# A change to a kernel

A Trainium2 kernel in raw Bass. Each change is traced through the code before it is run; then its result is given, and at the end why.

## The inputs

From the reference program:

~~~python
kernel_name = 'mk_adj_ffn_d1_adj_r2_2bd576'
~~~

The reference program's inputs, by name, type and shape:

~~~text
x: float32 [2048, 256]
adj: float32 [2048, 2048]
L0_gnn_Wq: float32 [256, 2048]
L0_gnn_Wk: float32 [256, 2048]
L0_gnn_Wv: float32 [256, 2048]
L0_gnn_Wout: float32 [2048, 256]
L0_ffn_gate_w: float32 [256, 8]
L0_ffn_gate_b: float32 [8]
L0_ffn_w1: float32 [8, 256, 1024]
L0_ffn_b1: float32 [8, 1024]
L0_ffn_w2: float32 [8, 1024, 256]
L0_ffn_b2: float32 [8, 256]
~~~

## The kernel

This version passes the check below. Parts that the changes do not touch are left out, as marked.

~~~python
from contextlib import ExitStack
import concourse.bass as bass
from concourse import mybir
ALU = mybir.AluOpType
ACT = mybir.ActivationFunctionType
F32 = mybir.dt.float32
F16 = mybir.dt.float16
U32 = mybir.dt.uint32
P = 128
BANK = 512
HALF = 1024
W_SCALE = 64.0
K_SCALE = 0.25
Q_SCALE = 0.125
MASKED = -1.0e30
MAX_FLOOR = -1.0e6
TINY = 1.0e-30
EPS = 1e-5
SCORE_BANKS_FREE = 2
PT_BANKS = 2
PT_SLOTS = 4
BIAS_SLOTS = 2
OUT_BANKS = 2
PROJ_AHEAD = 8
STAGES = 8
def graph_attention_moe(nc, x, adj, wq, wk, wv, wout, gate_w, gate_b, w1, b1, w2, b2, out, bias_dram):
    N, D = x.shape
    H = wq.shape[1] // D
    E, _, F = w1.shape
    TOP = 2
    DC = D // P
    NT = N // P
    C = N // (N // H)
    RB = N // H
    FC = F // P
    EQ = 4
    NE = 2 * EQ * TOP
    TOK = 512
    NQ = N // TOK
    GROUPS = N // BANK
    assert H == 8 and C == H and RB == 256 and DC == 2 and GROUPS == 4 and NT == 16
    with ExitStack() as ctx:
        def sb(name, shape, dt):
            return ctx.enter_context(nc.sbuf_tensor(name, shape, dt))
        def sem(name):
            return ctx.enter_context(nc.semaphore(name))
# ... lines 47 to 57 left out
        vT_hi = sb("vT_hi", [P, 2, DC, RB], F16)
        vT_lo = sb("vT_lo", [P, 2, DC, RB], F16)
# ... lines 60 to 70 left out
        x_norm = sb("x_norm", [P, 2, D], F32)
# ... lines 72 to 85 left out
        rowsum = sb("rowsum", [P, 2], F32)
        sum_ok = sb("sum_ok", [P, 2], F32)
        rinv = sb("rinv", [P, 2], F32)
# ... lines 89 to 101 left out
        EW = TOP * DC * F
# ... lines 103 to 110 left out
        psum = ctx.enter_context(nc.psum_tensor("psum", [P, 8, BANK], F32))
# ... lines 112 to 114 left out
        def bank(b):
            return psum[:, b]
# ... lines 117 to 131 left out
        wo_split = sem("wo_split")
        proj_ready = sem("proj_ready")
        proj_hi_ready = sem("proj_hi_ready")
        proj_split = sem("proj_split")
        scores_ready = sem("scores_ready")
        logits_ready = sem("logits_ready")
        negmax_ready = sem("negmax_ready")
        probs_ready = sem("probs_ready")
# ... lines 140 to 144 left out
        norm_steps = sem("norm_steps")
        rows_added = sem("rows_added")
# ... lines 147 to 176 left out
        x_rows = x.rearrange("(t p) d -> p t d", p=P)
        x_pos = x.rearrange("(s p c) d -> s p c d", s=2, p=P)
        out_pos = out.rearrange("(s p c) d -> s p c d", s=2, p=P)
        adj_pos = adj.rearrange("(s p c) m -> c s p m", s=2, p=P)
        rows_pos = [rows[:].rearrange("p (c s) d -> p s c d", s=2)[:, s] for s in range(2)]
        PC = 2 * RB
        pieces = [(w, b * PC, PC) for b in range(N // PC) for w in (wk, wv, wq)]
        pieces.insert(2, (wout, 0, DC))
        pieces += [(wout, j, min(4, H * DC - j)) for j in range(DC, H * DC, 4)]
        NW = len(pieces)
        NWO = sum(w is wout for w, _, _ in pieces)
        def stage_of(i):
            return i if i < STAGES else i % (STAGES // 2)
        def piece(i):
            w, at, n = pieces[i]
            if w is wout:
                src = wout[at * P:(at + n) * P, :].rearrange("(j p) d -> p j d", p=P)
                st = stage[stage_of(i)][:, 0:n * D].rearrange("p (j d) -> p j d", j=n)
                return src, st, wo_hi[:, at:at + n], wo_lo[:, at:at + n]
            m = (wk, wv, wq).index(w)
            src = w[:, at:at + n].rearrange("(k p) m -> p k m", p=P)
            st = stage[stage_of(i)].rearrange("p (k m) -> p k m", k=DC)
            return src, st, w_hi[:, m, :, at:at + n], w_lo[:, m, :, at:at + n]
        def piece_loaded(i):
            return stage_loaded[stage_of(i)], 16 * sum(stage_of(j) == stage_of(i) for j in range(i + 1))
        def piece_split(i):
            same = sum((w is wout) == (pieces[i][0] is wout) for w, _, _ in pieces[:i + 1])
            return (wo_split if pieces[i][0] is wout else w_split), same
        QF, QJ = F // EQ, FC // EQ
        def expert_piece(i, picked=None):
            e, quarter, second = i // (2 * EQ), i % (2 * EQ) // 2, i % 2
            st = stage[i // 2][:, (i % 2) * BANK:(i % 2 + 1) * BANK]
            src = None
            if second:
                st = st.rearrange("p (j d) -> p j d", j=QJ)
# ... lines 212 to 221 left out
        def expert_split(n, second):
            return 2 * (n // QJ) + 1 + second
        def own_wait(engine):
            engine.sem_inc(waited, 1)
        def by_position(tile):
            return tile.rearrange("p (c r) -> p c r", c=C)
        def by_column(tile):
            return tile.rearrange("p (r c) -> p c r", c=C)
        block = ctx.enter_context(nc.Block())
        @block.sync
        def _(sp):
            def load_rows(h):
                src = x_rows[:, 2 * h:2 * h + 2] if isinstance(h, int) else x_rows[:, bass.ds(2 * h, 2)]
                sp.dma_start(x_raw[:], src).then_inc(x_loaded, 16)
            load_rows(0)
            for i in range(NW):
# ... lines 238 to 240 left out
                src, st, _, _ = piece(i)
                sp.dma_start(st, src).then_inc(piece_loaded(i)[0], 16)
                if i == STAGES - 1:
                    for t in range(2):
# ... lines 245 to 262 left out
            def load_bias(h):
                with sp.Fori(0, NT // 2) as c:
                    for k in range(2):
                        sp.wait_ge(negmax_ready, NT * h + 2 * c + k + 1)
                        own_wait(sp)
                        sp.dma_start(bias[:, k], bias_dram[2 * c + k]).then_inc(bias_loaded[k], 16)
# ... lines 269 to 275 left out
            sp.wait_ge(pT_ready, 4 * H * NT)
            sp.wait_ge(logits_ready, 2 * H * NT + 2)
            picked = [sp.value_load(top_i[0:1, e:e + 1], min_val=0, max_val=E - 1) for e in range(TOP)]
            for i in range(NE):
                src, st, _, _ = expert_piece(i, picked)
                sp.dma_start(st, src).then_inc(e_loaded[i], 16)
                if i == 0:
                    for e in range(TOP):
# ... lines 284 to 298 left out
        def _(pool):
# ... lines 300 to 304 left out
            nc.gpsimd.affine_select(out=ident[:], in_=ident[:], compare_op=ALU.not_equal, fill=1.0, base=0,
                                    pattern=[[-1, P]], channel_multiplier=1).then_inc(consts_made, 1)
            def power(cols, base):
                pool.wait_ge(ln_steps, base + 1)
                nc.gpsimd.tensor_tensor(ln_r[:, cols], ln_v[:, cols], minus_half[:, cols], ALU.pow).then_inc(ln_steps, 1)
            power(slice(0, 2), 0)
            with pool.Fori(0, NT // 2) as c:
# ... lines 312 to 315 left out
            with pool.Fori(1, H) as h:
                power(slice(0, 2), 6 * h)
            def second_norm(pair, k, added):
                t = 2 * pair + k
                power(slice(k, k + 1), 6 * H + 6 * t)
                if added:
                    pool.wait_ge(x_normed, 2 * H + 1 + t)
                    own_wait(pool)
                    tile = x2_norm[:, t] if isinstance(t, int) else x2_norm[:, bass.ds(t, 1)].rearrange("p a d -> p (a d)")
                    nc.gpsimd.tensor_tensor(x2_sum[:], x2_sum[:], tile, ALU.add).then_inc(x2_summed, 1)
            with pool.Fori(0, NT // 2 - 1) as pair:
                for k in range(2):
                    second_norm(pair, k, True)
            for k in range(2):
                second_norm(NT // 2 - 1, k, k == 0)
            pool.wait_ge(b2_all_ready, 1)
            for t in range(NT):
                nc.gpsimd.tensor_tensor(rows[:, t], rows[:, t], b2_all[:], ALU.add).then_inc(b2_added, 1)
        PROJ = 4 * C
        def projected(c, k2, n):
            src = bank(3 * k2 + n if n < 3 else OUT0 + k2).rearrange("p (k n) -> p k n", k=2)
            cols = bass.ds(c * RB, RB)
            t = bass.ds(2 * c, 2)
            if n == 0:
                return src, kT_hi[:, :, cols], kT_lo[:, :, cols], K_SCALE / W_SCALE
            if n == 1:
                return src, vT_hi[:, k2], vT_lo[:, k2], 1.0 / W_SCALE
            if n == 2:
                return src, qT_hi[:, :, cols], qT_lo[:, :, cols], Q_SCALE / W_SCALE
            return src, vo[:, t, 0], vo[:, t, 1], 1.0 / W_SCALE
        def interleaved(split, project_out, after_pair=None):
            i = 4
            for pair in range(C // 2):
                for n in range(8):
                    project_out(pair, n)
                    if n % 2 == 1 and i < min(NW, 4 + 3 * (pair + 1) + (n // 2 if pair == 3 else 0)):
                        split(i)
                        i += 1
# ... lines 354 to 359 left out
        def _(pe):
            def three(o, a_hi, a_lo, b_hi, b_lo, first, last):
                nc.tensor.matmul(o, a_hi, b_hi, start=first, stop=False)
                nc.tensor.matmul(o, a_hi, b_lo, start=False, stop=False)
                return nc.tensor.matmul(o, a_lo, b_hi, start=False, stop=last)
            def transpose_rows(b, two_tiles, normed, hold=False):
                pe.wait_ge(x_normed, normed)
                for tt in range(2):
                    for k in range(DC):
                        mm = nc.tensor.transpose(bank(b)[:, k * RB + tt * P:k * RB + tt * P + P],
                                                 two_tiles[:, tt, k * P:(k + 1) * P], ident[:])
                mm.then_inc(xT_ready, 1)
            def project(h, pair, k2):
                base = h * PROJ + pair * 8
                c = 2 * pair + k2
                for n in range(3):
                    b = 3 * k2 + n
                    pe.wait_ge(w_split, 3 * pair + n + 1)
                    pe.wait_ge(proj_split, base + 4 * k2 + n + 1)
                    for d in range(DC):
                        for k in range(DC):
                            cols = bass.ds(c * RB + d * P, P)
                            mm = three(bank(b)[:, d * RB:(d + 1) * RB], w_hi[:, n, k, cols], w_lo[:, n, k, cols],
                                       xT_hi[:, k], xT_lo[:, k], k == 0, k == DC - 1)
                    mm.then_inc(proj_ready, 1)
                pe.wait_ge(rows_added, h * NT + OUT_BANKS)
                pe.wait_ge(proj_split, base + 4 * k2 + 4)
                pe.wait_ge(proj_split, base + 4 * k2 + 2 + PROJ_AHEAD)
                pe.wait_ge(wo_split, 1)
                for s in range(2):
                    for d in range(DC):
                        wr = bass.ds(h * DC + d, 1)
                        mm = three(bank(OUT0 + k2)[:, s * D:(s + 1) * D],
                                   vT_hi[:, k2, d, s * P:(s + 1) * P], vT_lo[:, k2, d, s * P:(s + 1) * P],
                                   wo_hi[:, wr, :], wo_lo[:, wr, :], d == 0, d == DC - 1)
                mm.then_inc(proj_ready, 1)
            def scores(g, unit2, s):
                if g % 2 == 0:
                    pe.wait_ge(logits_ready, unit2 + g // 2 + 1)
                q = bass.ds(s * P, P) if not isinstance(s, int) else slice(s * P, (s + 1) * P)
                for k in range(DC):
                    mm = three(bank(g), qT_hi[:, k, q], qT_lo[:, k, q],
                               kT_hi[:, k, g * BANK:(g + 1) * BANK], kT_lo[:, k, g * BANK:(g + 1) * BANK],
                               k == 0, k == DC - 1)
                if g % 2 == 1:
                    mm.then_inc(scores_ready, 1)
            def transpose_probs(g, par, group):
                pe.wait_ge(pT_split, group + 1)
                for b in range(4):
                    mm = nc.tensor.transpose(bank(PT0 + g % 2)[:, b * P:(b + 1) * P],
                                             logits[:, par, g * BANK + b * P:g * BANK + (b + 1) * P], ident[:])
                mm.then_inc(pT_ready, 1)
            def weigh(g, par, group):
                pe.wait_ge(pT_split, group + 1 + PT_BANKS)
                for b in range(4):
                    t = 4 * g + b
                    sl = slice(b * P, (b + 1) * P)
                    nc.tensor.matmul(bank(OUT0 + par), pT_hi[:, g, sl], vo[:, t].rearrange("p a d -> p (a d)"),
                                     start=(t == 0), stop=False)
                    mm = nc.tensor.matmul(bank(OUT0 + par)[:, D:2 * D], pT_lo[:, g, sl], vo[:, t, 0],
                                          start=False, stop=(t == NT - 1))
                mm.then_inc(pT_used, 1)
            pe.wait_ge(consts_made, 5)
            transpose_rows(0, x_norm, 2)
            def head(h, last):
                u2, g4, ub = h * (2 * NT), h * (4 * NT), h * NT
                pe.wait_ge(logits_ready, u2 + SCORE_BANKS_FREE)
                pe.wait_ge(pT_split, g4 + PT_BANKS)
                pe.wait_ge(xT_split, h + 1)
                own_wait(pe)
                with pe.Fori(0, C // 2) as pair:
                    for k2 in range(2):
                        project(h, pair, k2)
                pe.wait_ge(proj_split, h * PROJ + PROJ - 3 + PROJ_AHEAD)
                for s in range(2):
                    for g in range(GROUPS):
                        scores(g, u2 + 2 * s, s)
                pe.wait_ge(proj_split, h * PROJ + PROJ + PROJ_AHEAD)
                pe.wait_ge(probs_ready, ub + 1)
                for g in range(2):
                    transpose_probs(g, 0, g4 + g)
                with pe.Fori(1, NT // 2) as pair:
                    i = 2 * pair
                    for k2 in range(2):
                        for g in range(GROUPS):
                            scores(g, u2 + 2 * i + 2 * k2, i + k2)
                            group = g4 + 4 * i + (4 * k2 + g - 8)
                            if g < 2:
                                transpose_probs(g + 2, k2, group + 2)
                            else:
                                if g == 2:
                                    pe.wait_ge(probs_ready, ub + i + k2)
                                transpose_probs(g - 2, 1 - k2, group + 2)
                            if g == 0:
                                pe.wait_ge(rows_added, ub + i + (k2 - 1))
                            weigh(g, k2, group)
                at = g4 + 4 * (NT - 2)
                transpose_probs(2, 0, at + 2)
                transpose_probs(3, 0, at + 3)
                pe.wait_ge(rows_added, ub + NT - 1)
                for g in range(3):
                    weigh(g, 0, at + g)
                pe.wait_ge(probs_ready, ub + NT)
                transpose_probs(0, 1, at + 4)
                weigh(3, 0, at + 3)
                transpose_probs(1, 1, at + 5)
                pe.wait_ge(rows_added, ub + NT)
                weigh(0, 1, at + 4)
                pe.wait_ge(logits_ready, u2 + 2 * NT + SCORE_BANKS_FREE)
                if last:
                    x2_group(0)
                else:
                    transpose_rows(0, x_norm, 2 * h + 4)
                transpose_probs(2, 1, at + 6)
                weigh(1, 1, at + 5)
                if last:
                    x2_group(1)
                transpose_probs(3, 1, at + 7)
                weigh(2, 1, at + 6)
                if last:
                    x2_group(2)
                    x2_group(3)
                else:
                    pe.wait_ge(wo_split, NWO)
                weigh(3, 1, at + 7)
            def x2_group(g):
                if g >= 6:
                    pe.wait_ge(xT_split, H + g - 5)
                transpose_rows(g % 6, x2_norm[:, 2 * g:2 * g + 2], 2 * H + 2 * g + 2)
            with pe.Fori(0, H - 1) as h:
                head(h, False)
            head(H - 1, True)
            pe.wait_ge(pT_split, 4 * H * NT + PT_BANKS)
            for g in range(4, 7):
                x2_group(g)
            pe.wait_ge(rows_added, H * NT + OUT_BANKS - 1)
            pe.wait_ge(x2_summed, NT - 1)
            pe.wait_ge(x_normed, 2 * H + NT)
# ... lines 498 to 501 left out
            mm.then_inc(pooled_ready, 1)
            pe.wait_ge(rows_added, H * NT + OUT_BANKS)
            pe.wait_ge(gate_loaded, 32)
            pe.wait_ge(gate_steps, 1)
# ... lines 506 to 512 left out
            NH = TOP * FC
            def hidden(q, n):
                e, j = divmod(n, FC)
                tok = bass.ds(q * TOK, TOK)
                pe.wait_ge(e_split, expert_split(n, False))
                pe.wait_ge(gelu_ready, q * NH + n + 1)
                for k in range(DC):
                    mm = three(bank(n % 2), w1_hi[:, e, k, j * P:(j + 1) * P], w1_lo[:, e, k, j * P:(j + 1) * P],
                               x2T_hi[:, k, tok], x2T_lo[:, k, tok], k == 0, k == DC - 1)
                mm.then_inc(hid_ready, 1)
            def outputs(q, m):
# ... lines 524 to 534 left out
                mm.then_inc(hid_used, 1)
            def quarter(q, first, last):
                for n in range(1, NH + 1):
                    if n < NH:
                        hidden(q, n)
                    elif not last:
                        hidden(q + 1, 0)
                    if first and n == 1:
                        pe.wait_ge(weights_bcast, 1)
                        pe.wait_ge(b2_steps, 2)
                        nc.tensor.matmul(bank(6)[:, D:2 * D], ones[0:1, :], b2_mix[:, 1],
                                         start=True, stop=True).then_inc(b2_ready, 1)
                    outputs(q, n - 1)
# ... lines 548 to 556 left out
        def _(act):
            def copy_xT(b, dst, ready):
                act.wait_ge(xT_ready, ready)
                nc.scalar.activation(dst, bank(b).rearrange("p (k n) -> p k n", k=DC), ACT.Copy).then_inc(xT_hi_ready, 1)
            def copy_proj(base, c, n):
                k2 = n // 4
                act.wait_ge(proj_ready, base + n + 1)
                src, dst, _, scale = projected(c, k2, n % 4)
                nc.scalar.activation(dst, src, ACT.Copy, scale=scale).then_inc(proj_hi_ready, 1)
            def exp_row(par, unit):
                act.wait_ge(negmax_ready, unit + 1 + BIAS_SLOTS)
                nc.scalar.activation(logits[:, par], logits[:, par], ACT.Exp, bias=negmax[:, par:par + 1],
                                     scale=1.0, accum_out=rowsum[:, par:par + 1]).then_inc(probs_ready, 1)
            def copy_pT(g, group):
                act.wait_ge(pT_used, group + 1)
                act.wait_ge(pT_ready, group + 1)
                nc.scalar.activation(pT_hi[:, g], bank(PT0 + g % 2), ACT.Copy).then_inc(pT_hi_ready, 1)
            def copy_out(par, unit, group_end):
                act.wait_ge(pT_used, group_end + PT_SLOTS)
                act.wait_ge(rows_added, unit + 1)
                nc.scalar.activation(out_lo[:, par], bank(OUT0 + par)[:, D:2 * D], ACT.Copy).then_inc(out_lo_ready, 1)
            def split_hi(i):
                _, st, hi, _ = piece(i)
                act.wait_ge(*piece_loaded(i))
                nc.scalar.activation(hi, st, ACT.Copy, scale=W_SCALE).then_inc(w_hi_ready, 1)
            def expert_hi(i):
                _, st, hi, _ = expert_piece(i)
                act.wait_ge(e_loaded[i], 16)
                scale = wts_all[:, i // (2 * EQ):i // (2 * EQ) + 1] if i % 2 else W_SCALE
                nc.scalar.activation(hi, st, ACT.Copy, scale=scale).then_inc(e_hi_ready, 1)
# ... lines 587 to 589 left out
            act.sem_inc(pT_used, PT_SLOTS)
            act.sem_inc(rows_added, OUT_BANKS)
            act.sem_inc(proj_split, PROJ_AHEAD)
            def head(h, first, last):
                g4, ub = h * (4 * NT), h * NT
                if first:
                    interleaved(split_hi, lambda pair, n: copy_proj(8 * pair, 2 * pair + n // 4, n))
                else:
                    with act.Fori(0, C // 2) as pair:
                        for n in range(8):
                            copy_proj(h * PROJ + 8 * pair, 2 * pair + n // 4, n)
                exp_row(0, ub)
                for g in range(2):
                    copy_pT(g, g4 + g)
                with act.Fori(1, NT // 2) as pair:
                    i = 2 * pair
                    for k2 in range(2):
                        at = g4 + 4 * i + (4 * k2 - 8)
                        copy_pT(2, at + 2)
                        exp_row(1 - k2, ub + i + (k2 - 1))
                        copy_pT(3, at + 3)
                        copy_pT(0, at + 4)
                        copy_pT(1, at + 5)
                        copy_out(k2, ub + i + (k2 - 2), at + 4)
                at = g4 + 4 * (NT - 2)
                copy_pT(2, at + 2)
                copy_pT(3, at + 3)
                exp_row(1, ub + NT - 1)
                copy_pT(0, at + 4)
                copy_pT(1, at + 5)
                copy_out(0, ub + NT - 2, at + 4)
                if last:
                    copy_x2T(0)
                else:
                    copy_xT(0, xT_hi[:], h + 2)
                copy_pT(2, at + 6)
                if last:
                    copy_x2T(1)
                copy_pT(3, at + 7)
                if last:
                    copy_x2T(2)
                    copy_x2T(3)
                copy_out(1, ub + NT - 1, at + 8)
            def copy_x2T(g):
                copy_xT(g % 6, x2T_hi[:, :, g * RB:(g + 1) * RB], H + g + 1)
            nc.scalar.preload_act_table(ACT.Exp)
            split_hi(0)
            copy_xT(0, xT_hi[:], 1)
# ... lines 638 to 653 left out
            def gelu(q, n):
                act.wait_ge(hid_ready, q * TOP * FC + n + 1)
                act.wait_ge(hid_split, q * TOP * FC + n + 1)
                nc.scalar.activation(hid[:, n % 2], bank(n % 2), ACT.Gelu, bias=b1T[:, n:n + 1],
                                     scale=1.0 / W_SCALE).then_inc(gelu_ready, 1)
            expert_hi(0)
            act.wait_ge(weights_bcast, 1)
# ... lines 661 to 674 left out
        def _(dve):
            def split_lo(i):
                _, st, hi, lo = piece(i)
                dve.wait_ge(w_hi_ready, i + 1)
                nc.vector.scalar_tensor_tensor(lo, st, W_SCALE, hi, ALU.mult, ALU.subtract).then_inc(piece_split(i)[0], 1)
            def expert_lo(i):
                _, st, hi, lo = expert_piece(i)
                scale = wts_all[:, i // (2 * EQ):i // (2 * EQ) + 1] if i % 2 else W_SCALE
                dve.wait_ge(e_hi_ready, i + 1)
                nc.vector.scalar_tensor_tensor(lo, st, scale, hi, ALU.mult, ALU.subtract).then_inc(e_split, 1)
            def row_stats(src, slot, made):
                nc.vector.bn_stats(stats[:, slot], src).then_inc(stats_made, 1)
                dve.wait_ge(stats_made, made)
                own_wait(dve)
                nc.vector.bn_aggr(mv[:, slot], stats[:, slot]).then_inc(stats_joined, 1)
            def inverse_std(cols, joined, base):
                dve.wait_ge(stats_joined, joined)
                own_wait(dve)
                nc.vector.tensor_scalar(ln_v[:, cols], mv[:, cols, 1], EPS, None, ALU.add).then_inc(ln_steps, 1)
                dve.wait_ge(ln_steps, base + 2)
                nc.vector.tensor_tensor(ln_t[:, cols], ln_r[:, cols], ln_r[:, cols], ALU.mult).then_inc(ln_steps, 1)
                dve.wait_ge(ln_steps, base + 3)
                nc.vector.tensor_tensor(ln_u[:, cols], ln_t[:, cols], ln_v[:, cols], ALU.mult).then_inc(ln_steps, 1)
                dve.wait_ge(ln_steps, base + 4)
                nc.vector.tensor_scalar(ln_w[:, cols], ln_u[:, cols], -0.5, 1.5, ALU.mult, ALU.add).then_inc(ln_steps, 1)
                dve.wait_ge(ln_steps, base + 5)
                nc.vector.tensor_tensor(ln_rstd[:, cols], ln_w[:, cols], ln_r[:, cols], ALU.mult).then_inc(ln_steps, 1)
            def normalise(dst, src, slot, steps):
                dve.wait_ge(ln_steps, steps)
                nc.vector.tensor_scalar(dst, src, mv[:, slot, 0:1], ln_rstd[:, slot:slot + 1],
                                        ALU.subtract, ALU.mult).then_inc(x_normed, 1)
            def head_rows(h):
                dve.wait_ge(x_loaded, 16 * h + 16)
                own_wait(dve)
                for t in range(2):
                    row_stats(x_raw[:, t], t, 2 * h + t + 1)
                inverse_std(slice(0, 2), 2 * h + 2, 6 * h)
                for t in range(2):
                    normalise(x_norm[:, t], x_raw[:, t], t, 6 * h + 6)
            def one_tile(of, t):
                return of[:, t] if isinstance(t, int) else of[:, bass.ds(t, 1)].rearrange("p a d -> p (a d)")
            def split_xT(b, hi, lo, ready):
                dve.wait_ge(xT_hi_ready, ready)
                nc.vector.tensor_tensor(lo, bank(b).rearrange("p (k n) -> p k n", k=DC), hi,
                                        ALU.subtract).then_inc(xT_split, 1)
            def split_proj(base, c, n):
                dve.wait_ge(proj_hi_ready, base + n + 1)
                src, hi, lo, scale = projected(c, n // 4, n % 4)
                nc.vector.scalar_tensor_tensor(lo, src, scale, hi, ALU.mult, ALU.subtract).then_inc(proj_split, 1)
            def bias_half(half, par, unit2, loaded):
                cols = slice(half * HALF, (half + 1) * HALF)
                dve.wait_ge(scores_ready, unit2 + half + 1)
                if half == 0:
                    dve.wait_ge(*loaded)
                else:
                    dve.wait_ge(logits_ready, unit2 + 1 + SCORE_BANKS_FREE)
                own_wait(dve)
                nc.vector.tensor_tensor_reduce(
                    logits[:, par, cols], psum[:, 2 * half:2 * half + 2].rearrange("p b n -> p (b n)"),
                    bias[:, par, cols], 2.0, MAX_FLOOR if half == 0 else max_a[:, par:par + 1], ALU.add, ALU.max,
                    (max_a if half == 0 else max_b)[:, par:par + 1]).then_inc(logits_ready, 1)
                if half == 1:
                    dve.wait_ge(logits_ready, unit2 + 2 + SCORE_BANKS_FREE)
                    nc.vector.tensor_scalar(negmax[:, par:par + 1], max_b[:, par:par + 1], -1.0, None,
                                            ALU.mult).then_inc(negmax_ready, 1)
            def split_pT(g, group):
                dve.wait_ge(pT_hi_ready, group + 1)
                nc.vector.tensor_tensor(pT_lo[:, g], bank(PT0 + g % 2), pT_hi[:, g], ALU.subtract).then_inc(pT_split, 1)
            def add_rows(par, unit, unit3, t):
                one = slice(par, par + 1)
                nc.vector.tensor_scalar(sum_ok[:, one], rowsum[:, one], TINY, None, ALU.max).then_inc(norm_steps, 1)
                dve.wait_ge(out_lo_ready, unit + 1)
                nc.vector.tensor_tensor(out_sum[:], bank(OUT0 + par)[:, 0:D], out_lo[:, par], ALU.add).then_inc(norm_steps, 1)
                dve.wait_ge(norm_steps, unit3 + 1)
                nc.vector.reciprocal(rinv[:, one], sum_ok[:, one]).then_inc(norm_steps, 1)
                dve.wait_ge(norm_steps, unit3 + 3)
                tile = one_tile(rows, t)
                nc.vector.scalar_tensor_tensor(tile, out_sum[:], rinv[:, one], tile, ALU.mult, ALU.add).then_inc(rows_added, 1)
            def mask(t, par, stored):
                dve.wait_ge(adj_loaded[par], 8 * (t - par) + 16)
                if stored:
                    dve.wait_ge(bias_stored[par], 8 * (t - par))
                nc.vector.tensor_scalar(by_position(bias[:, par]), by_column(adj_raw[:, par]), 0.0, MASKED,
                                        ALU.is_equal, ALU.mult).then_inc(mask_made, 1)
            def head(h, first, last):
                u2, g4, ub, u3 = h * (2 * NT), h * (4 * NT), h * NT, h * (3 * NT)
                def bias_there(t, par):
                    if first:
                        return bias_made, t + 1
                    return bias_loaded[par], h * (8 * NT) + 8 * t + (16 - 8 * par - 8 * NT)
                def finish(t, par):
                    add_rows(par, ub + t, u3 + 3 * t, t)
                    if last:
                        dve.wait_ge(rows_added, ub + t + 1 + OUT_BANKS)
                        own_wait(dve)
                        row_stats(one_tile(rows, t), par, 2 * H + t + 1)
                def second_norm(t, par):
                    inverse_std(slice(par, par + 1), 2 * H + t + 1, 6 * H + 6 * t)
                    normalise(one_tile(x2_norm, t), one_tile(rows, t), par, 6 * H + 6 * t + 6)
                def steps(i, masks, normed):
                    for k2 in range(2):
                        at = g4 + 4 * i + (4 * k2 - 8)
                        bias_half(1, 1 - k2, u2 + 2 * i + (2 * k2 - 2), None)
                        if k2 < masks:
                            mask(i + (k2 + 1), 1 - k2, True)
                        split_pT(2, at + 2)
                        if k2 >= 2 - normed:
                            second_norm(i + (k2 - 3), 1 - k2)
                        bias_half(0, k2, u2 + 2 * i + 2 * k2, bias_there(i + k2, k2))
                        split_pT(3, at + 3)
                        split_pT(0, at + 4)
                        split_pT(1, at + 5)
                        finish(i + (k2 - 2), k2)
                if first:
                    def first_masks(pair):
                        if pair in (1, 2):
                            if pair == 1:
                                dve.wait_ge(w_split, STAGES - 1)
                            mask(pair - 1, pair - 1, False)
                    interleaved(split_lo, lambda pair, n: split_proj(8 * pair, 2 * pair + n // 4, n), first_masks)
                    dve.wait_ge(w_split, NW - NWO)
                    dve.wait_ge(wo_split, NWO)
                else:
                    with dve.Fori(0, C // 2) as pair:
                        for n in range(8):
                            split_proj(h * PROJ + pair * 8, 2 * pair + n // 4, n)
                bias_half(0, 0, u2, bias_there(0, 0))
                bias_half(1, 0, u2, None)
                if first:
                    mask(2, 0, True)
                bias_half(0, 1, u2 + 2, bias_there(1, 1))
                for g in range(2):
                    split_pT(g, g4 + g)
                if first:
                    with dve.Fori(1, NT // 2 - 1) as pair:
                        steps(2 * pair, 2, 0)
                    steps(NT - 2, 1, 0)
                elif last:
                    steps(2, 0, 1)
                    with dve.Fori(2, NT // 2) as pair:
                        steps(2 * pair, 0, 2)
                else:
                    with dve.Fori(1, NT // 2) as pair:
                        steps(2 * pair, 0, 0)
                at = g4 + 4 * (NT - 2)
                bias_half(1, 1, u2 + 2 * NT - 2, None)
                split_pT(2, at + 2)
                split_pT(3, at + 3)
                if last:
                    second_norm(NT - 3, 1)
                else:
                    head_rows(h + 1)
                split_pT(0, at + 4)
                split_pT(1, at + 5)
                finish(NT - 2, 0)
                if last:
                    split_x2T(0)
                else:
                    split_xT(0, xT_hi[:], xT_lo[:], h + 2)
                split_pT(2, at + 6)
                if last:
                    second_norm(NT - 2, 0)
                    split_x2T(1)
                split_pT(3, at + 7)
                if last:
                    split_x2T(2)
                    split_x2T(3)
                finish(NT - 1, 1)
                if last:
                    second_norm(NT - 1, 1)
            def split_x2T(g):
                cols = slice(g * RB, (g + 1) * RB)
                split_xT(g % 6, x2T_hi[:, :, cols], x2T_lo[:, :, cols], H + g + 1)
            head_rows(0)
            split_lo(0)
            split_xT(0, xT_hi[:], xT_lo[:], 1)
            for i in range(1, 4):
                split_lo(i)
            head(0, True, False)
            with dve.Fori(1, H - 1) as h:
                head(h, False, False)
            head(H - 1, False, True)
            split_x2T(4)
            dve.wait_ge(pooled_ready, 1)
            nc.vector.tensor_scalar(pooledT[:], bank(6)[:, 0:DC], 1.0 / N, None, ALU.mult).then_inc(gate_steps, 1)
            dve.wait_ge(gate_mm, 1)
            nc.vector.tensor_tensor(gate[:], bank(7)[0:1, 0:E], gb[:], ALU.add).then_inc(gate_steps, 1)
            dve.wait_ge(gate_steps, 2)
            nc.vector.max(top_v[:], gate[:]).then_inc(gate_steps, 1)
            dve.wait_ge(gate_steps, 3)
            nc.vector.max_index(top_i[:], top_v[:], gate[:]).then_inc(experts_picked, 1)
            nc.vector.tensor_tensor(gdiff[:, 0:1], top_v[:, 1:2], top_v[:, 0:1], ALU.subtract).then_inc(gate_steps, 1)
            split_x2T(5)
            dve.wait_ge(gate_exp, 1)
            nc.vector.tensor_scalar(gdiff[:, 2:3], gdiff[:, 1:2], 1.0, None, ALU.add).then_inc(gate_steps, 1)
            dve.wait_ge(gate_steps, 5)
            nc.vector.reciprocal(wts[:, 0:1], gdiff[:, 2:3]).then_inc(gate_steps, 1)
            dve.wait_ge(gate_steps, 6)
            nc.vector.tensor_tensor(wts[:, 1:2], gdiff[:, 1:2], wts[:, 0:1], ALU.mult).then_inc(gate_steps, 1)
            split_x2T(6)
            split_x2T(7)
            dve.wait_ge(gate_mm, 2)
            nc.vector.tensor_scalar(wts_all[:], bank(6)[:, 8:8 + TOP], W_SCALE, None, ALU.mult).then_inc(weights_bcast, 1)
            expert_lo(0)
            dve.wait_ge(b1T_ready, 1)
            nc.vector.tensor_copy(b1T[:], bank(7)[:, 16:16 + TOP * FC]).then_inc(b1T_copied, 1)
            dve.wait_ge(b_loaded, 64)
            nc.vector.tensor_scalar(b2_mix[:, 0], b2_rows[:, 0], wts[:, 0:1], None, ALU.mult).then_inc(b2_steps, 1)
            dve.wait_ge(weights_bcast, 1)
            expert_lo(1)
# ... lines 885 to 888 left out
            NH = TOP * FC
            def split_hidden(q, n):
                dve.wait_ge(hid_used, q * NH + n + 1)
                dve.wait_ge(gelu_ready, q * NH + n + 1 + 2)
                nc.vector.tensor_copy(pT_hi[:, n % 4], hid[:, n % 2]).then_inc(hid_hi_ready, 1)
                dve.wait_ge(hid_hi_ready, q * NH + n + 1)
                nc.vector.tensor_tensor(pT_lo[:, n % 4], hid[:, n % 2], pT_hi[:, n % 4],
                                        ALU.subtract).then_inc(hid_split, 1)
            def add_experts(q):
                for t in range(4):
                    if t < 3:
                        dve.wait_ge(y_ready, 3 * q + t + 1)
                    else:
                        dve.wait_ge(hid_used, q * NH + NH + 4)
                    dve.wait_ge(b2_added, 4 * q + t + 1)
                    tile = one_tile(rows, 4 * q + t)
                    nc.vector.scalar_tensor_tensor(tile, bank(Y0 + t)[:, 0:D], 1.0 / W_SCALE, tile,
                                                   ALU.mult, ALU.add).then_inc(y_added, 1)
# ... lines 907 to 920 left out
_NAMES = ["x", "adj", "L0_gnn_Wq", "L0_gnn_Wk", "L0_gnn_Wv", "L0_gnn_Wout", "L0_ffn_gate_w", "L0_ffn_gate_b",
          "L0_ffn_w1", "L0_ffn_b1", "L0_ffn_w2", "L0_ffn_b2"]
def kernel(**inputs):
# ... lines 924 to 929 left out
    for name in _NAMES:
        a = np.ascontiguousarray(inputs[name])
        arrays[f"in_{name}"] = a
        args.append(nc.dram_tensor(f"in_{name}", a.shape, _mybir.dt.from_np(a.dtype), kind="ExternalInput").ap())
    n, d = inputs["x"].shape
    out = nc.dram_tensor("out_rows", (n, d), _mybir.dt.float32, kind="ExternalOutput").ap()
    bias = nc.dram_tensor("bias_tiles", (n // 128, 128, n), _mybir.dt.float32, kind="Internal").ap()
# ... lines 937 to 940 left out
~~~

## The check

Each version is built for the chip and then run in the instruction-level simulator with its race detector on. The run must end, and the outputs must be finite and agree with the reference within bounds. A version can fail by a data race, a semaphore race, a deadlock, NaN or inf, wrong values, a read of memory that it has not written, or a refusal by the build. The simulator fills memory that was never written with NaN and refuses most reads of bytes that still belong to an earlier tile. The race detector takes semaphore waits and drains, with what follows from them, as order. Queue order serves between TensorE's matmuls and transposes, except in the row-tile case below; on another engine it does not order a compute instruction's write after an earlier compute instruction's read, whatever the distance. It also counts as data races, when nothing orders them, two engines on one PSUM bank and 32-partition quadrant, reads included; two matmuls from different row tiles of one tiling mode into one bank and quadrant; and two Pool instructions in which different Q7 cores both read or both write the same 16 partitions, the cores being counted from each operand's start partition. A wait on an engine's compute instruction covers its earlier compute instructions. Most reads of SBUF or PSUM bytes last written under another tensor's name are refused, padding included.

## Change 1, to the kernel above

~~~diff
--- before.py
+++ after.py
@@ -180,7 +180,7 @@
         adj_pos = adj.rearrange("(s p c) m -> c s p m", s=2, p=P)
         rows_pos = [rows[:].rearrange("p (c s) d -> p s c d", s=2)[:, s] for s in range(2)]
         PC = 2 * RB
-        pieces = [(w, b * PC, PC) for b in range(N // PC) for w in (wk, wv, wq)]
+        pieces = [(w, b * PC, PC) for b in range(N // PC) for w in (wv, wk, wq)]
         pieces.insert(2, (wout, 0, DC))
         pieces += [(wout, j, min(4, H * DC - j)) for j in range(DC, H * DC, 4)]
         NW = len(pieces)
@@ -193,7 +193,7 @@
                 src = wout[at * P:(at + n) * P, :].rearrange("(j p) d -> p j d", p=P)
                 st = stage[stage_of(i)][:, 0:n * D].rearrange("p (j d) -> p j d", j=n)
                 return src, st, wo_hi[:, at:at + n], wo_lo[:, at:at + n]
-            m = (wk, wv, wq).index(w)
+            m = (wv, wk, wq).index(w)
             src = w[:, at:at + n].rearrange("(k p) m -> p k m", p=P)
             st = stage[stage_of(i)].rearrange("p (k m) -> p k m", k=DC)
             return src, st, w_hi[:, m, :, at:at + n], w_lo[:, m, :, at:at + n]
@@ -337,9 +337,9 @@
             cols = bass.ds(c * RB, RB)
             t = bass.ds(2 * c, 2)
             if n == 0:
+                return src, vT_hi[:, k2], vT_lo[:, k2], 1.0 / W_SCALE
+            if n == 1:
                 return src, kT_hi[:, :, cols], kT_lo[:, :, cols], K_SCALE / W_SCALE
-            if n == 1:
-                return src, vT_hi[:, k2], vT_lo[:, k2], 1.0 / W_SCALE
             if n == 2:
                 return src, qT_hi[:, :, cols], qT_lo[:, :, cols], Q_SCALE / W_SCALE
             return src, vo[:, t, 0], vo[:, t, 1], 1.0 / W_SCALE
@@ -384,7 +384,7 @@
                     mm.then_inc(proj_ready, 1)
                 pe.wait_ge(rows_added, h * NT + OUT_BANKS)
                 pe.wait_ge(proj_split, base + 4 * k2 + 4)
-                pe.wait_ge(proj_split, base + 4 * k2 + 2 + PROJ_AHEAD)
+                pe.wait_ge(proj_split, base + 4 * k2 + 1 + PROJ_AHEAD)
                 pe.wait_ge(wo_split, 1)
                 for s in range(2):
                     for d in range(DC):
@@ -430,7 +430,7 @@
                 with pe.Fori(0, C // 2) as pair:
                     for k2 in range(2):
                         project(h, pair, k2)
-                pe.wait_ge(proj_split, h * PROJ + PROJ - 3 + PROJ_AHEAD)
+                pe.wait_ge(proj_split, h * PROJ + PROJ - 2 + PROJ_AHEAD)
                 for s in range(2):
                     for g in range(GROUPS):
                         scores(g, u2 + 2 * s, s)
@@ -453,35 +453,26 @@
                             if g == 0:
                                 pe.wait_ge(rows_added, ub + i + (k2 - 1))
                             weigh(g, k2, group)
-                at = g4 + 4 * (NT - 2)
-                transpose_probs(2, 0, at + 2)
-                transpose_probs(3, 0, at + 3)
-                pe.wait_ge(rows_added, ub + NT - 1)
-                for g in range(3):
-                    weigh(g, 0, at + g)
-                pe.wait_ge(probs_ready, ub + NT)
-                transpose_probs(0, 1, at + 4)
-                weigh(3, 0, at + 3)
-                transpose_probs(1, 1, at + 5)
-                pe.wait_ge(rows_added, ub + NT)
-                weigh(0, 1, at + 4)
-                pe.wait_ge(logits_ready, u2 + 2 * NT + SCORE_BANKS_FREE)
-                if last:
-                    x2_group(0)
-                else:
-                    transpose_rows(0, x_norm, 2 * h + 4)
-                transpose_probs(2, 1, at + 6)
-                weigh(1, 1, at + 5)
-                if last:
-                    x2_group(1)
-                transpose_probs(3, 1, at + 7)
-                weigh(2, 1, at + 6)
-                if last:
-                    x2_group(2)
-                    x2_group(3)
-                else:
-                    pe.wait_ge(wo_split, NWO)
-                weigh(3, 1, at + 7)
+                for k2 in range(2):
+                    for g in range(GROUPS):
+                        group = g4 + 4 * (NT - 2 + k2) + g
+                        if g < 2:
+                            transpose_probs(g + 2, k2, group + 2)
+                        elif k2 == 0:
+                            if g == 2:
+                                pe.wait_ge(probs_ready, ub + NT)
+                            transpose_probs(g - 2, 1, group + 2)
+                        if g == 0:
+                            pe.wait_ge(rows_added, ub + NT - 1 + k2)
+                        if k2 == 1 and g == 2:
+                            pe.wait_ge(logits_ready, u2 + 2 * NT + SCORE_BANKS_FREE)
+                            if last:
+                                for group_of_rows in range(4):
+                                    x2_group(group_of_rows)
+                            else:
+                                pe.wait_ge(wo_split, NWO)
+                                transpose_rows(0, x_norm, 2 * h + 4)
+                        weigh(g, k2, group)
             def x2_group(g):
                 if g >= 6:
                     pe.wait_ge(xT_split, H + g - 5)
@@ -601,34 +592,26 @@
                 exp_row(0, ub)
                 for g in range(2):
                     copy_pT(g, g4 + g)
+                exp_row(1, ub + 1)
                 with act.Fori(1, NT // 2) as pair:
                     i = 2 * pair
                     for k2 in range(2):
                         at = g4 + 4 * i + (4 * k2 - 8)
-                        copy_pT(2, at + 2)
-                        exp_row(1 - k2, ub + i + (k2 - 1))
-                        copy_pT(3, at + 3)
-                        copy_pT(0, at + 4)
-                        copy_pT(1, at + 5)
+                        for n in range(4):
+                            copy_pT((n + 2) % 4, at + 2 + n)
+                        exp_row(k2, ub + i + k2)
                         copy_out(k2, ub + i + (k2 - 2), at + 4)
                 at = g4 + 4 * (NT - 2)
-                copy_pT(2, at + 2)
-                copy_pT(3, at + 3)
-                exp_row(1, ub + NT - 1)
-                copy_pT(0, at + 4)
-                copy_pT(1, at + 5)
+                for n in range(4):
+                    copy_pT((n + 2) % 4, at + 2 + n)
                 copy_out(0, ub + NT - 2, at + 4)
+                copy_pT(2, at + 6)
+                copy_pT(3, at + 7)
                 if last:
-                    copy_x2T(0)
+                    for g in range(4):
+                        copy_x2T(g)
                 else:
                     copy_xT(0, xT_hi[:], h + 2)
-                copy_pT(2, at + 6)
-                if last:
-                    copy_x2T(1)
-                copy_pT(3, at + 7)
-                if last:
-                    copy_x2T(2)
-                    copy_x2T(3)
                 copy_out(1, ub + NT - 1, at + 8)
             def copy_x2T(g):
                 copy_xT(g % 6, x2T_hi[:, :, g * RB:(g + 1) * RB], H + g + 1)
@@ -687,10 +670,11 @@
                 dve.wait_ge(stats_made, made)
                 own_wait(dve)
                 nc.vector.bn_aggr(mv[:, slot], stats[:, slot]).then_inc(stats_joined, 1)
-            def inverse_std(cols, joined, base):
+            def add_eps(cols, joined):
                 dve.wait_ge(stats_joined, joined)
                 own_wait(dve)
                 nc.vector.tensor_scalar(ln_v[:, cols], mv[:, cols, 1], EPS, None, ALU.add).then_inc(ln_steps, 1)
+            def inverse_std(cols, base):
                 dve.wait_ge(ln_steps, base + 2)
                 nc.vector.tensor_tensor(ln_t[:, cols], ln_r[:, cols], ln_r[:, cols], ALU.mult).then_inc(ln_steps, 1)
                 dve.wait_ge(ln_steps, base + 3)
@@ -703,12 +687,14 @@
                 dve.wait_ge(ln_steps, steps)
                 nc.vector.tensor_scalar(dst, src, mv[:, slot, 0:1], ln_rstd[:, slot:slot + 1],
                                         ALU.subtract, ALU.mult).then_inc(x_normed, 1)
-            def head_rows(h):
+            def head_stats(h):
                 dve.wait_ge(x_loaded, 16 * h + 16)
                 own_wait(dve)
                 for t in range(2):
                     row_stats(x_raw[:, t], t, 2 * h + t + 1)
-                inverse_std(slice(0, 2), 2 * h + 2, 6 * h)
+                add_eps(slice(0, 2), 2 * h + 2)
+            def head_rows(h):
+                inverse_std(slice(0, 2), 6 * h)
                 for t in range(2):
                     normalise(x_norm[:, t], x_raw[:, t], t, 6 * h + 6)
             def one_tile(of, t):
@@ -768,13 +754,13 @@
                         dve.wait_ge(rows_added, ub + t + 1 + OUT_BANKS)
                         own_wait(dve)
                         row_stats(one_tile(rows, t), par, 2 * H + t + 1)
+                        add_eps(slice(par, par + 1), 2 * H + t + 1)
                 def second_norm(t, par):
-                    inverse_std(slice(par, par + 1), 2 * H + t + 1, 6 * H + 6 * t)
+                    inverse_std(slice(par, par + 1), 6 * H + 6 * t)
                     normalise(one_tile(x2_norm, t), one_tile(rows, t), par, 6 * H + 6 * t + 6)
                 def steps(i, masks, normed):
                     for k2 in range(2):
                         at = g4 + 4 * i + (4 * k2 - 8)
-                        bias_half(1, 1 - k2, u2 + 2 * i + (2 * k2 - 2), None)
                         if k2 < masks:
                             mask(i + (k2 + 1), 1 - k2, True)
                         split_pT(2, at + 2)
@@ -783,6 +769,7 @@
                         bias_half(0, k2, u2 + 2 * i + 2 * k2, bias_there(i + k2, k2))
                         split_pT(3, at + 3)
                         split_pT(0, at + 4)
+                        bias_half(1, k2, u2 + 2 * i + 2 * k2, None)
                         split_pT(1, at + 5)
                         finish(i + (k2 - 2), k2)
                 if first:
@@ -803,6 +790,7 @@
                 if first:
                     mask(2, 0, True)
                 bias_half(0, 1, u2 + 2, bias_there(1, 1))
+                bias_half(1, 1, u2 + 2, None)
                 for g in range(2):
                     split_pT(g, g4 + g)
                 if first:
@@ -817,8 +805,9 @@
                     with dve.Fori(1, NT // 2) as pair:
                         steps(2 * pair, 0, 0)
                 at = g4 + 4 * (NT - 2)
-                bias_half(1, 1, u2 + 2 * NT - 2, None)
                 split_pT(2, at + 2)
+                if not last:
+                    head_stats(h + 1)
                 split_pT(3, at + 3)
                 if last:
                     second_norm(NT - 3, 1)
@@ -827,24 +816,21 @@
                 split_pT(0, at + 4)
                 split_pT(1, at + 5)
                 finish(NT - 2, 0)
+                split_pT(2, at + 6)
+                split_pT(3, at + 7)
                 if last:
-                    split_x2T(0)
+                    second_norm(NT - 2, 0)
+                    for g in range(4):
+                        split_x2T(g)
                 else:
                     split_xT(0, xT_hi[:], xT_lo[:], h + 2)
-                split_pT(2, at + 6)
-                if last:
-                    second_norm(NT - 2, 0)
-                    split_x2T(1)
-                split_pT(3, at + 7)
-                if last:
-                    split_x2T(2)
-                    split_x2T(3)
                 finish(NT - 1, 1)
                 if last:
                     second_norm(NT - 1, 1)
             def split_x2T(g):
                 cols = slice(g * RB, (g + 1) * RB)
                 split_xT(g % 6, x2T_hi[:, :, cols], x2T_lo[:, :, cols], H + g + 1)
+            head_stats(0)
             head_rows(0)
             split_lo(0)
             split_xT(0, xT_hi[:], xT_lo[:], 1)
~~~

### Trace

1. Hunks in order.
 - `pieces` and `m`: wv and wk swap places. Touches stage, w_hi, w_lo, w_split.
 - `projected`: n=0 is now V, n=1 is K. Banks 0/3 and 1/4.
 - `project`: the wait before the vo product drops from +2 to +1 on proj_split.
 - PE head: the wait before scores rises from PROJ-3 to PROJ-2.
 - PE tail: unrolled lines become a loop over k2 and g. Touches banks PT0, OUT0, 0..3, and probs_ready, rows_added, logits_ready, wo_split.
 - ACT head: `exp_row` for row r moves into the step of row r, after four copies. Touches logits, rowsum, negmax.
 - DVE: `add_eps` and `head_stats` are split off. Touches ln_v, mv, ln_steps.
 - DVE `steps`, prologue and tail: `bias_half(1, ...)` of row r moves into the step of row r. Touches logits, max_b, negmax, and its order against the rowsum read.

2. Weight order. Is each projection given its own weight? `m = (wv, wk, wq).index(w)` fills w_hi[:, 0] with V. `project` uses w_hi[:, n] and `projected` returns vT for n=0. Pieces run V, K, wout, Q, then V, K, Q. `wait_ge(w_split, 3 * pair + n + 1)` counts only non-wout pieces, so pair 0 needs 1, 2, 3 for V, K, Q. This closes.

3. The vo wait. For h=0, pair=0, k2=0, V is the first split, so proj_split is 8+1 when vT_lo is written; the new wait is 0+0+1+8=9. For pair 3, k2=1, base is 24: V is split index 28, count 29+8=37, and the wait is 24+4+1+8=37. The split follows the ACT copy through proj_hi_ready, so vT_hi is covered as well.

4. The scores wait. K of c=7 is n=1 of k2=1, split index 29 of 32, count 30 = PROJ-2. The wait is PROJ-2+8, which matches. Bank 3 holds V of c=7, index 28, also covered. Rows 0 and 1 read Q columns 0..255, which belong to c=0. Banks 4 to 7 are touched after the later wait for PROJ+8. This closes.

5. Reuse of logits. With r=i+k2, a DVE step now runs split 2 of row r-2, bias half 0 of r, split 3 of r-2, split 0 of r-1, bias half 1 of r, split 1 of r-1, finish of r-2. Can half 1 of row 2 overwrite groups 2 and 3 of row 0 in logits[:, 0] before their transposes? `split_pT(3, at + 3)` precedes it and waits on pT_hi_ready, which follows pT_ready from the PE transpose. Half 0 covers groups 0 and 1, split a step earlier. This closes.

6. Does the loop still move? At r=2, PE runs scores(0), transposes row 0 group 2, and weighs. At g=2 it waits for probs_ready 2; ACT issued `exp_row(1, ub + 1)` before its loop, and negmax of row 1 comes from the DVE prologue `bias_half(1, 1, u2 + 2, None)`. From PE, that needs only the prologue scores of row 1. Half 1 of row 2 needs scores(3), which comes after weigh(2) and so after split index 2 of row 0, issued earlier by DVE. The transpose of row 1 group 1 needs pT_split 6, four real splits plus two of credit. Those are groups 0 to 3 of row 0, all before half 1 on DVE. ACT reaches exp of row 2 after copying group 1 of row 1. No cycle appears here; a middle trip r=8 has the same offsets.

7. Reuse of rowsum. exp of row r writes `accum_out=rowsum[:, par:par + 1]`. `add_rows` of row r-2 reads the same column: `nc.vector.tensor_scalar(sum_ok[:, one], rowsum[:, one], TINY, None, ALU.max)`. What holds exp of row 2 until finish(0) has read rowsum[:, 0]?
 - exp waits only `act.wait_ge(negmax_ready, unit + 1 + BIAS_SLOTS)`.
 - Before the change, the negmax of row r was produced in the step of row r+1, after finish(r-2). DVE queue position together with negmax_ready therefore covered the read.
 - Now `bias_half(1, k2, ...)` stands ahead of `split_pT(1, at + 5)` and `finish(i + (k2 - 2), k2)` in the same step. negmax_ready for row 2 is raised before finish(0) is reached.

8. Could another edge on ACT cover it? Ahead of exp of row 2, ACT has four `copy_pT` calls, waiting on pT_used and pT_ready from PE. For the last, group 5, PE needed pT_split 6, that is, row 0 group 3; this too precedes finish(0). The rows_added wait inside `copy_out` for row 0 comes after the exp, and asks for count 1 of an initial 2. At r=8 the preceding copy_out is of row 5 and waits for rows_added 6, four real additions, rows 0 to 3; finish(6) is not included. PE's rows_added wait at r=8 is 7, five additions, rows 0 to 4. Nothing reaches the read.

9. In the other direction, DVE reaches finish(0) after split 1 of row 1, released by pT_hi_ready from the copy just before exp of row 2. Both engines are then free at once: ACT may write rowsum[:, 0] for row 2 while DVE reads it for row 0. The Trainium skill's big-picture page states that engines run in parallel and synchronise only through semaphores. A late read would also divide row 0 by row 2's sum. The long exp may leave the numbers right in time, but the detector needs an order, and none exists. This is a data race on rowsum, first at r=2 of head 0 and then for each row up to 15.

10. The tail. PE row 15 group 2 needs pT_split g4+63, so 61 splits, reaching row 15 group 0, which DVE does before finish(14). finish(14) needs weigh(3) of row 14, issued earlier. x2_group(0..3) needs second norms of rows 0 to 7, long done. ACT and DVE take row 15 groups 2 and 3, then the xT work, in PE's order. No hang is found.

11. ln_steps. In the last head, add_eps(t) is issued in finish(t), and second_norm(t) follows in the next step before finish(t+1). The count runs 6H+6t+1, Pool's +2, up to +6. For the other heads, head_stats(h+1) then head_rows(h+1) give 6(h+1)+1 and onwards. This closes.

12. Weighing. The projection swap, the logits reuse and the tail hold as traced. The new operands are the same tiles on the same engines, so a build refusal is not indicated. The rowsum conflict lacks an order on every schedule and is met in the first loop trip of head 0. Wrong values would be only a possible consequence of it. The forecast is a data race between exp's accumulator write and DVE's read of rowsum.

Verdict before the run: it fails with a data race (chance of passing: 4 in 100).

### Result

The version failed with a data race.

~~~text
RaceCondition: Single-core race (core 0)
WRITE(rowsum) without proper synchronization with prior op READ(rowsum) which is DVE instruction #87, but this WRITE is only synchronized with DVE instructions through #85.
Prior Instruction I-4626 : DVE TensorScalarPtr out=[dt.float32@sum_ok_set:[[2, 128], [1, 1]]] in=[dt.float32@rowsum_set:[[2, 128], [1, 1]], 0.000000000000000000000000000001] op0=AluOpType.max reverse0=False op1=AluOpType.bypass reverse1=False apply_transpose=False is_tensor_scalar_addr=False is_scalar_tensor_tensor=False is_tensor_tensor_scan=False negate_second_output=False  update:S[norm_steps]++1
Current Instruction I-3742 : ACT Activation wait:S[negmax_ready]>=R[Activation_tmp_3739] out=[dt.float32@logits_set:[[4096, 128], [1, 2048]], dt.float32@rowsum_set:[[2, 128], [1, 1]]] in=[dt.float32@logits_set:[[4096, 128], [1, 2048]], dt.float32@negmax_set:[[2, 128], [1, 1]], 1, 0] func=ActivationFunctionType.Exp  update:S[probs_ready]++1
~~~

## Trying a fix

Steps 7 to 9 found this fault. DVE #87 is the `sum_ok` read of `rowsum` (I-4626). The ACT exp (I-3742), released through `negmax_ready`, is ordered only after DVE #85. The repair can issue that read ahead of `bias_half(1, k2, ...)`, so the same wait covers it.

~~~diff
--- before.py
+++ after.py
@@ -727,7 +727,9 @@
                 dve.wait_ge(pT_hi_ready, group + 1)
                 nc.vector.tensor_tensor(pT_lo[:, g], bank(PT0 + g % 2), pT_hi[:, g], ALU.subtract).then_inc(pT_split, 1)
+            def floor_sum(par):
+                one = slice(par, par + 1)
+                nc.vector.tensor_scalar(sum_ok[:, one], rowsum[:, one], TINY, None, ALU.max).then_inc(norm_steps, 1)
             def add_rows(par, unit, unit3, t):
                 one = slice(par, par + 1)
-                nc.vector.tensor_scalar(sum_ok[:, one], rowsum[:, one], TINY, None, ALU.max).then_inc(norm_steps, 1)
                 dve.wait_ge(out_lo_ready, unit + 1)
                 nc.vector.tensor_tensor(out_sum[:], bank(OUT0 + par)[:, 0:D], out_lo[:, par], ALU.add).then_inc(norm_steps, 1)
@@ -770,4 +772,5 @@
                         split_pT(3, at + 3)
                         split_pT(0, at + 4)
+                        floor_sum(k2)
                         bias_half(1, k2, u2 + 2 * i + 2 * k2, None)
                         split_pT(1, at + 5)
@@ -816,4 +819,5 @@
                 split_pT(0, at + 4)
                 split_pT(1, at + 5)
+                floor_sum(0)
                 finish(NT - 2, 0)
                 split_pT(2, at + 6)
@@ -825,4 +829,5 @@
                 else:
                     split_xT(0, xT_hi[:], xT_lo[:], h + 2)
+                floor_sum(1)
                 finish(NT - 1, 1)
                 if last:
~~~

The read of row r-2 now precedes row r's negmax, whose semaphore releases exp. Its data are ordered by the earlier `pT_hi_ready` waits. `norm_steps` still rises three times per row in the same order, and the previous row's wait for `unit3 + 3` protects `sum_ok`. The moved instruction carries no wait and no cross-engine wait is added, so no new cycle arises. The remaining risk is a fault elsewhere in the reordered tail, hidden by this early stop. Chance of passing: 85 in 100.

The patched version passed the check.

The run confirms that issuing the `sum_ok` read ahead of `bias_half(1, k2, ...)` closes the race, and that no second fault stood behind it for this check; the patched version was not run on a chip. It cures the fault and keeps the change, giving up only that one small DVE instruction now precedes row r's negmax. Another place, not run, would be a `norm_steps` wait with credit in `exp_row`, with DVE's own waits on `norm_steps` raised by the same credit. The hunks were not tested singly.

## Why change 1 failed

The deciding rule is the check's: only waits and drains, and what follows from them, order one engine against another, and a wait on a compute instruction covers the earlier compute instructions of its engine. In the passing kernel, row r's half 1 ran in step r+1, after `finish(r-2)`, so the negmax wait covered the read.

The Trainium skill's big-picture page calls unsynchronised concurrent access a real hazard. On a chip the read would probably finish while the 2048-column exp still runs, but nothing guarantees it; not run.

The trace in hindsight. The forecast was right. Step 7 decided it by comparing where negmax is raised with where `finish` reads rowsum. Step 8 ruled out other edges, and its counts recompute: at r=8 the preceding `copy_out` covers rows 0 to 3 and the PE wait rows 0 to 4. Steps 3 and 4 recount to 37 and 30, and step 10's 61 splits do end at row 15 group 0. The credits on `proj_split` and `rows_added` are printed; that on `pT_split` was inferred. The patched version's pass supports steps 2 to 6, 10 and 11 for the check, since it keeps the lines they trace, apart from where the `sum_ok` read stands. Step 12's "first loop trip" is likely, not named by the message.

To carry over. When a producer that releases another engine is moved earlier in a software-pipelined step, list every read or write of the reused slot that used to precede it on its queue, including small side outputs such as an `accum_out` column.
